# Rescheduling of maxima chunks, filler steps and Pool work, with more score banks near the end and the Wo high half on ScalarE

A Trainium2 kernel in raw Bass, reviewed for correctness before it was run.

## The reference

~~~python
import numpy as np
import jax
import jax.numpy as jnp
def _softmax(x, axis=-1):
    return jax.nn.softmax(x, axis=axis)
def _gelu(x):
    return jax.nn.gelu(x, approximate=True)
def _silu(x):
    return jax.nn.silu(x)
def _sigmoid(x):
    return jax.nn.sigmoid(x)
def _layernorm(x, axis=-1, eps=1e-05):
    m = jnp.mean(x, axis=axis, keepdims=True)
    v = jnp.var(x, axis=axis, keepdims=True)
    return (x - m) / jnp.sqrt(v + eps)
def _scatter_add(tgt, idx, src, axis=0):
    return tgt.at[idx].add(src)
def _segment_sum(src, seg, n):
    return jax.ops.segment_sum(src, seg, n)
kernel_name = 'mk_seq_postln_d1_jaxref_r8_7c0e26'
def setup_inputs(seed: int=0):
    np.random.seed(seed)
    _w = jnp.asarray
    def _L0_attn_setup():
        import jax, jax.numpy as jnp
        import numpy as np
        B, T, D = (1, 256, 512)
        H, G = (32, 8)
        HD = D // H
        REP = H // G
        KV_DIM = 2 * HD * G
        key = jax.random.key(seed)
        k0, k1, k2, k3 = jax.random.split(key, 4)
        x = jax.random.normal(k0, (B, T, D), dtype=jnp.float32)
        Wq = jax.random.normal(k1, (D, D), dtype=jnp.float32) * 0.02
        Wkv = jax.random.normal(k2, (D, KV_DIM), dtype=jnp.float32) * 0.02
        Wo = jax.random.normal(k3, (D, D), dtype=jnp.float32) * 0.02
        bo = jnp.zeros((D,), dtype=jnp.float32)
        return {'x': x, 'Wq': Wq, 'Wkv': Wkv, 'Wo': Wo, 'bo': bo}
    _L0_attn_in = _L0_attn_setup()
    def _L0_ffn_setup():
        import jax, jax.numpy as jnp
        import numpy as np
        B_, S, D_IN, D_OUT = (4, 256, 512, 512)
        N, RANK, ALPHA = (8, 16, 32)
        SCALE = ALPHA / RANK
        key = jax.random.key(seed)
        kx, ka, kb, kw, kbias = jax.random.split(key, 5)
        x = jax.random.normal(kx, (B_, S, D_IN), dtype=jnp.float32)
        lora_A = jax.random.normal(ka, (N, RANK, D_IN), dtype=jnp.float32) * (1.0 / np.sqrt(D_IN))
        lora_B = jax.random.normal(kb, (N, D_OUT, RANK), dtype=jnp.float32) * (1.0 / np.sqrt(RANK))
        W = jax.random.normal(kw, (D_OUT, D_IN), dtype=jnp.float32) * (1.0 / np.sqrt(D_IN))
        bias = jax.random.normal(kbias, (D_OUT,), dtype=jnp.float32) * 0.01
        lora_weights = jnp.full((N,), 1.0 / N, dtype=jnp.float32)
        return {'x': x, 'lora_A': lora_A, 'lora_B': lora_B, 'W': W, 'bias': bias, 'lora_weights': lora_weights}
    _L0_ffn_in = _L0_ffn_setup()
    _d = {'L0_attn_x': _L0_attn_in['x'], 'L0_attn_Wq': _L0_attn_in['Wq'], 'L0_attn_Wkv': _L0_attn_in['Wkv'], 'L0_attn_Wo': _L0_attn_in['Wo'], 'L0_attn_bo': _L0_attn_in['bo'], 'L0_ffn_lora_A': _L0_ffn_in['lora_A'], 'L0_ffn_lora_B': _L0_ffn_in['lora_B'], 'L0_ffn_W': _L0_ffn_in['W'], 'L0_ffn_bias': _L0_ffn_in['bias'], 'L0_ffn_lora_weights': _L0_ffn_in['lora_weights']}
    _x0 = _d['L0_attn_x']
    _d['L0_attn_x'] = jax.random.normal(jax.random.fold_in(jax.random.key(seed), 1), (1, 1024, 512), dtype=_x0.dtype)
    del _x0
    return _d
def reference(L0_attn_x, L0_attn_Wq, L0_attn_Wkv, L0_attn_Wo, L0_attn_bo, L0_ffn_lora_A, L0_ffn_lora_B, L0_ffn_W, L0_ffn_bias, L0_ffn_lora_weights):
    def _L0_attn_ref(x, Wq, Wkv, Wo, bo):
        import jax, jax.numpy as jnp
        import numpy as np
        B, T, D = (1, 256, 512)
        H, G = (32, 8)
        HD = D // H
        REP = H // G
        KV_DIM = 2 * HD * G
        b, t, d = x.shape
        q = jnp.dot(x, Wq).reshape(b, t, H, HD).transpose(0, 2, 1, 3)
        kv = jnp.dot(x, Wkv).reshape(b, t, G, 2, HD).transpose(2, 3, 0, 1, 4)
        k, v = (kv[:, 0], kv[:, 1])
        k = jnp.broadcast_to(k[:, :, None], (G, b, REP, t, HD)).reshape(b, H, t, HD)
        v = jnp.broadcast_to(v[:, :, None], (G, b, REP, t, HD)).reshape(b, H, t, HD)
        scores = jnp.einsum('bhqd,bhkd->bhqk', q, k)
        causal = jnp.triu(jnp.ones((t, t), dtype=bool), 1)
        scores = jnp.where(causal[None, None], -jnp.inf, scores)
        weights = jax.nn.softmax(scores * (1.0 / HD ** 0.5), axis=-1)
        ctx = jnp.einsum('bhqk,bhkd->bhqd', weights, v)
        ctx = ctx.transpose(0, 2, 1, 3).reshape(b, t, d)
        return jnp.dot(ctx, Wo) + bo
    def _L0_ffn_ref(x, lora_A, lora_B, W, bias, lora_weights):
        import jax, jax.numpy as jnp
        import numpy as np
        B_, S, D_IN, D_OUT = (4, 256, 512, 512)
        N, RANK, ALPHA = (8, 16, 32)
        SCALE = ALPHA / RANK
        h = jnp.einsum('bsd,nrd->nbsr', x, lora_A)
        coef = (SCALE * lora_weights)[:, None, None]
        lora_out = jnp.einsum('nbsr,nor->bso', h, lora_B * coef)
        base = jnp.einsum('bsd,od->bso', x, W) + bias
        return base + lora_out
    x = L0_attn_x
    x = _layernorm(x + _L0_attn_ref(x, L0_attn_Wq, L0_attn_Wkv, L0_attn_Wo, L0_attn_bo), axis=-1)
    x = _layernorm(x + _L0_ffn_ref(x, L0_ffn_lora_A, L0_ffn_lora_B, L0_ffn_W, L0_ffn_bias, L0_ffn_lora_weights), axis=-1)
    return x
_drawn_inputs = setup_inputs
def setup_inputs(seed=0):
    import zlib
    import numpy as np
    out = dict(_drawn_inputs(seed))
    spreads = {'L0_attn_bo': (0.0, 0.1), 'L0_ffn_lora_weights': (0.125, 0.2)}
    factors = {'L0_attn_Wq': 8.0, 'L0_attn_Wkv': 3.362, 'L0_attn_Wo': 3.759, 'L0_ffn_bias': 8.0}
    for name, (base, spread) in spreads.items():
        noise = np.random.default_rng([zlib.crc32(name.encode()), seed]).standard_normal(out[name].shape)
        drawn = base * np.exp(spread * noise) if base else spread * noise
        out[name] = jnp.asarray(drawn.astype(out[name].dtype))
    for name, factor in factors.items():
        out[name] = (out[name] * factor).astype(out[name].dtype)
    return out
~~~

## The kernel before

This version passed the check below.

Parts that the change does not touch are left out, as marked.

~~~python
import numpy as np
import concourse.bass as bass
from concourse import mybir
from contextlib import ExitStack
F32 = mybir.dt.float32
F32R = mybir.dt.float32r
BF16 = mybir.dt.bfloat16
ACT = mybir.ActivationFunctionType
ALU = mybir.AluOpType
AX = mybir.AxisListType.X
P = 128
LOWEST = -3.0e38
EPS = 1e-5
ONE_ONE = float(np.array([0x3F803F80], np.uint32).view(np.float32)[0])
ALPHA = 32
def postln_kernel(nc, x, wq, wkv, wo, bo, lora_a, lora_b, w, bias, lora_w, out):
    _, T, D = x.shape
    N_LORA, RANK, _ = lora_a.shape
    HD = 16
    H = D // HD
    G = wkv.shape[1] // (2 * HD)
    REP = H // G
    NC = D // P
    NT = T // P
    HT = T // 2
    TB = HT // P
    KD = G * HD
    HC = P // HD
    SCALE = 1.0 / HD ** 0.5
    LORA_SCALE = ALPHA / RANK
    assert KD == P and N_LORA * RANK == P and D == HT == 512 and REP == 4 and NC == TB == 4
    NPART = 3
    ROWS = 6 * HD
    NROW = ROWS + NPART
    NU = 2 * G
    CYCLES = [(u, kb) for u in range(NU) for kb in range(TB * (1 + u // G))]
    FIRST = [CYCLES.index((u, 0)) for u in range(NU)]
    NCYC = len(CYCLES)
    LEAD = 3
    SLOTS = 5
    NP_BUF = 3
    def half_of(u):
        return u // G
    def heads_per_bank(width):
        return min(REP, HT // width) if width <= HT // 2 else 1
    def heads_in_banks(width):
        n = heads_per_bank(width)
        return [range(j, j + n) for j in range(0, REP, n)]
    CHUNKS = []
    for u in range(NU):
        for qb in range(TB):
            if half_of(u):
                CHUNKS += [(u, qb, 0, range(j, j + 1)) for j in range(REP)]
            CHUNKS += [(u, qb, 1, heads) for heads in heads_in_banks((qb + 1) * P)]
    UNIT_CHUNKS = [sum(1 for ch in CHUNKS if ch[0] < u) for u in range(NU + 1)]
    def chunk_cost(ch):
        _, qb, own, heads = ch
        if not own:
            return 65 + HT
        return len(heads) * (65 + P) + (65 + len(heads) * qb * P if qb else 0)
    COST = [0]
    for ch in CHUNKS:
        COST.append(COST[-1] + chunk_cost(ch))
    def chunks_due(c):
        level = FIRST[G] - LEAD
        if c + LEAD >= NCYC:
            return len(CHUNKS)
        if c >= level:
            v, o = CYCLES[c + LEAD]
            a, b, part = COST[UNIT_CHUNKS[v + 1]], COST[UNIT_CHUNKS[min(NU, v + 2)]], o / (2 * TB)
        else:
            a, b, part = COST[UNIT_CHUNKS[START_UNITS]], COST[UNIT_CHUNKS[G + 1]], c / level
        due = a + (b - a) * part
        return sum(1 for x in COST[1:] if x <= due + 1)
    START_UNITS = 2
    def chunks_of_cycle(c):
        lot = range(chunks_due(c), chunks_due(c + 1))
        return [lot[len(lot) * q // 4:len(lot) * (q + 1) // 4] for q in range(4)]
    def rows_cycle(u):
        return FIRST[u] - LEAD if u else -1
    ROWS_AT = {rows_cycle(u): u for u in range(1, NU)}
    def score_width(cyc):
        u, kb = CYCLES[cyc]
        return HT - max(0, kb - TB * half_of(u)) * P
    SCORE_BANKS = [0]
    for c in range(NCYC):
        SCORE_BANKS.append(SCORE_BANKS[-1] + len(heads_in_banks(score_width(c))))
    PLAN_A = [(("xT", 0, c), 0) for c in range(NC)]
    PLAN_A += [(("K", 0, 0), 0), (("Q", 0, 0), 0), (("V", 0, 0), 0), (("Q", 0, 1), 0), (("VT", 0, 0), 0)]
    PLAN_A += [(("xT", 1, c), 0) for c in range(NC)]
    PLAN_A += [(("Q", 0, 2), 5), (("K", 1, 0), 11), (("V", 1, 0), 15), (("Q", 0, 3), 20), (("VT", 1, 0), 22)]
    JOBS = [job for job, _ in PLAN_A]
    NJOB_A = len(JOBS)
    ROWS0_AFTER = 15
    LATER = [("Q", 1, c) for c in range(NC)] + [("bT", 0, 0)] + [("WE", 0, c) for c in range(NC)]
    JOBS += LATER
    JOB = {job: n for n, job in enumerate(JOBS)}
    RING = 4
    BY_ACT = ("V", "VT")
    PROJ = [j for j in JOBS if j[0] in ("K", "Q")]
    PROJ_A = sum(1 for j in JOBS[:NJOB_A] if j in PROJ)
    def chunks_of_job(n, part):
        before, due = PLAN_A[n - 1][1] if n else 0, PLAN_A[n][1]
        a, b = (before + (max(before, due) - before) * p // 3 for p in (part, part + 1))
        return range(a, b)
    def nth(job, kinds):
        return sum(1 for j in JOBS[:JOB[job] + 1] if j[0] in kinds)
    DVE_KINDS = ("xT", "K", "Q", "bT", "WE")
    HIGH_KINDS = ("xT", "K", "Q", "WE")
    STEPS = [(kind, b, 0) for b in range(TB) for kind in ("T1a", "T1b", "T2", "WO", "T3", "FF")]
    FILL = {2 * n: job for n, job in enumerate(LATER)}
    FILL.update({FIRST[G] + 2 * (n + 1): job for n, job in enumerate(STEPS)})
    assert max(FILL) < NCYC - 2 and not set(FILL) & set(ROWS_AT)
    B0 = TB
    TAIL = [("T1", 0), ("T1", 1), ("T2", 0), ("T2", 1), ("T1", 2), ("WO", 0), ("T1", 3), ("T2", 2), ("WO", 1),
            ("T2", 3), ("WO", 2), ("T3", 0), ("WO", 3), ("T3", 1), ("FF", 0), ("T3", 2), ("FF", 1), ("T3", 3),
            ("FF", 2), ("FF", 3)]
    TAIL_DVE = [("T1", 0), ("T1", 1), ("T2", 0), ("T2", 1), ("T1", 2), ("WO", 0), ("T1", 3), ("N1", 0), ("T2", 2),
                ("WO", 1), ("T2", 3), ("N1", 1), ("WO", 2), ("T3", 0), ("N1", 2), ("WO", 3), ("T3", 1), ("N1", 3),
                ("FF", 0), ("T3", 2), ("N2", 0), ("FF", 1), ("T3", 3), ("N2", 1), ("FF", 2), ("N2", 2), ("FF", 3),
                ("N2", 3)]
    TAIL_POOL = [("root", 0), ("bias", 0), ("root", 1), ("bias", 1), ("root", 2), ("root", 3), ("root", 0),
                 ("bias", 2), ("root", 1), ("bias", 3), ("root", 2), ("root", 3)]
    def tail_bank(kind, i):
        return {"T1": 2 * (i % 2), "T2": 4 + i % 2, "T3": 4 + i % 2, "WO": 6 + i % 2, "FF": i}[kind]
    ctx = ExitStack()
    with ctx:
        def sb(name, shape, dt=F32):
            return ctx.enter_context(nc.sbuf_tensor(name, shape, dt))
        def sem(name):
            return ctx.enter_context(nc.semaphore(name))
        MAX_BANKS, ST_BANKS = 3, 3
        X = sb("X", [P, NT, D])
        RAW = sb("RAW", [P, NU, HT])
        wq_raw = RAW[:, G:G + 4, :]
        w_raw = RAW[:, G:G + 4, :]
        wo_raw = RAW[:, G + 4:G + 8, :]
        XT = sb("XT", [P, 2, NC, T], F32R)
        WE = XT[:, 0, :, 0:D]
        WEL = XT[:, 1, :, 0:D]
        CT = XT[:, :, :, D:D + 2 * P].rearrange("p a c (b t) -> p b a c t", b=2)
        X1T = XT[:, :, :, D + 2 * P:D + 4 * P].rearrange("p a c (b t) -> p b a c t", b=2)
        WQ = sb("WQ", [P, 2, NC, D + 2 * KD], F32R)
        QS = sb("QS", [P, SLOTS, REP, HT], BF16)
        KS = sb("KS", [P, G, T], BF16)
        VX = sb("VX", [P, NT, G, 2 * HD])
        PB = sb("PB", [P, NP_BUF, REP, HT])
# ... lines 148 to 151 left out
        mask = sb("mask", [P, P])
        scrap = sb("scrap", [P, 2 * REP, P])
        coef = sb("coef", [P, N_LORA])
        MX = sb("MX", [P, 2, TB, REP, 3])
        NM = sb("NM", [P, 2, TB, REP])
        NM2 = sb("NM2", [P, 2, TB, REP])
        NMP = sb("NMP", [P, 2, TB, NPART, REP], BF16)
        NMR = sb("NMR", [P, 2, HT], BF16)
# ... lines 160 to 164 left out
        TC = sb("TC", [P, 9, D])
        CTX = [TC[:, 0, :], TC[:, 1, :]]
        X1 = [TC[:, 2, :], TC[:, 3, :]]
        X1B = [TC[:, 4, :], TC[:, 5, :]]
        OUT = [TC[:, 6, :], TC[:, 7, :]]
        Y = TC[:, 8, :]
        a_raw, bT = TC[:, 0, :], TC[:, 8, :]
        b_raw = TC[:, 1, :].rearrange("p (c n r) -> p c n r", c=NC, n=N_LORA)
        wkv_raw = TC[:, 2:4, :].rearrange("p a n -> p (a n)").rearrange("p (c n) -> p c n", c=NC)
# ... lines 174 to 177 left out
        PS = ctx.enter_context(nc.psum_tensor("PS", [P, 8, 512], F32))
        PV_BANK, MISC = 6, 7
        scr_q = nc.dram_tensor("scr_q", (2, NC, NPART, P, HT), BF16).ap()
        scr_k = nc.dram_tensor("scr_k", (2, NPART, KD, HT), BF16).ap()
        x_in = [[sem(f"x_in{h}{c}") for c in range(NC)] for h in range(2)]
        wkv_in, wq_in, ab_in, w_in, wo_in, bo_in = (sem(n) for n in (
            "wkv_in", "wq_in", "ab_in", "w_in", "wo_in", "bo_in"))
        consts = sem("consts")
        job_done = sem("job_done")
        job_freed = sem("job_freed")
        v_read = sem("v_read")
        act_copied = sem("act_copied")
        wk_split = sem("wk_split")
        wv_high, wv_split = sem("wv_high"), sem("wv_split")
        wq_high, wq_split = sem("wq_high"), sem("wq_split")
        b_scaled, wo_split = sem("b_scaled"), sem("wo_split")
        rest_split = sem("rest_split")
        parts_ready = sem("parts_ready")
        parts_out = [sem(f"parts_out{b}") for b in range(2)]
        ks_in = [sem(f"ks_in{h}") for h in range(2)]
        qs_in = [sem(f"qs_in{s}") for s in range(SLOTS)]
        max_scores = sem("max_scores")
        max_read = sem("max_read")
        nm_parts = sem("nm_parts")
        nm_turned = sem("nm_turned")
        nm_rows = sem("nm_rows")
        nm_in = sem("nm_in")
        scores = sem("scores")
        probs = sem("probs")
        masked = sem("masked")
        pv_done = sem("pv_done")
        raw_out = sem("raw_out")
        xr_ready = sem("xr_ready")
        dve_step, pool_step = sem("dve_step"), sem("pool_step")
        t1_done, t2_done, wo_done, t3_done, ffn_done = (sem(n) for n in (
            "t1_done", "t2_done", "wo_done", "t3_done", "ffn_done"))
        ctx_ready, ct_hi, ct_ready = sem("ctx_ready"), sem("ct_hi"), sem("ct_ready")
        ln_var, ln_root = sem("ln_var"), sem("ln_root")
        y1_read, x1_ready, x1_hi, x1t_ready = (sem(n) for n in ("y1_read", "x1_ready", "x1_hi", "x1t_ready"))
        x1b_ready, y2_read, out_ready = sem("x1b_ready"), sem("y2_read"), sem("out_ready")
        out_done = [sem(f"out_done{b}") for b in range(2)]
        def score_bank(e):
            return MAX_BANKS + e % ST_BANKS
        def job_bank(n):
            return PS[:, 3 + n % RING if n < NJOB_A else MISC, :]
        def freed(job):
            kind, b, _ = job
            if kind == "rows":
                return nm_rows, b + 1
            if kind in ("T1a", "T1b"):
                return ctx_ready, 2 * b + (2 if kind == "T1b" else 1)
            if kind in ("T2", "WO", "T3", "FF"):
                return {"T2": ct_ready, "WO": y1_read, "T3": x1t_ready, "FF": y2_read}[kind], b + 1
            if kind in BY_ACT:
                return v_read, nth(job, BY_ACT)
            return job_freed, nth(job, DVE_KINDS)
        MISC_ORDER = [("rows", 0, 0)] + [FILL[c] if c in FILL else ("rows", ROWS_AT[c], 0)
                                         for c in range(NCYC) if c in FILL or c in ROWS_AT]
        def blocks(bank):
            return bank.rearrange("p (c t) -> p c t", c=NC)
        def wq_part(half, k):
            return WQ[:, half, :, k * P:(k + 1) * P].rearrange("p c (d j) -> p c d j", d=HD)
        def wq_part_raw(k):
            return wq_raw[:, :, k * P:(k + 1) * P].rearrange("p c (j d) -> p c d j", d=HD)
# ... lines 242 to 245 left out
        def _(sp):
            for c in range(NC):
                sp.dma_start(X[:, 0:TB, c * P:(c + 1) * P], x_v[0][:, :, c * P:(c + 1) * P]).then_inc(x_in[0][c], 16)
            sp.dma_start(wkv_raw, wkv.rearrange("(c p) n -> p c n", p=P)).then_inc(wkv_in, 16)
            sp.dma_start(wq_raw, wq.rearrange("(c p) n -> p c n", p=P)).then_inc(wq_in, 16)
            for c in range(NC):
                sp.dma_start(X[:, TB:NT, c * P:(c + 1) * P], x_v[1][:, :, c * P:(c + 1) * P]).then_inc(x_in[1][c], 16)
            sp.dma_start(bo_bc, bo.partition_broadcast(P)).then_inc(bo_in, 16)
            sp.dma_start(bias_bc[:, :], bias.partition_broadcast(P)).then_inc(bo_in, 16)
            def parts_to_dram(n):
                kind, h, c = PROJ[n]
                sp.wait_ge(parts_ready, n + 1)
                dst = scr_k[h] if kind == "K" else scr_q[h, c]
                sp.dma_start(dst.rearrange("a p t -> p a t"), parts[:, n % 2, :, :])\
                    .then_inc(parts_out[n % 2], 16)
# ... lines 261 to 270 left out
            def load_queries(u):
# ... lines 272 to 274 left out
                if u >= SLOTS:
                    sp.wait_ge(scores, SCORE_BANKS[FIRST[u - SLOTS + 1]])
                parts_landed(PROJ.index(("Q", h, c)))
                row = 0
# ... lines 279 to 291 left out
            for n in range(PROJ_A):
# ... lines 293 to 299 left out
                if n == 2:
                    sp.dma_start(wo_raw, wo.rearrange("(c p) n -> p c n", p=P)).then_inc(wo_in, 16)
                    sp.wait_ge(wq_split, NC)
                    sp.dma_start(w_raw, w.rearrange("(c p) n -> p c n", p=P)).then_inc(w_in, 16)
# ... lines 304 to 328 left out
        def _(pool):
            step = [0]
            def link(ins):
                step[0] += 1
                ins.then_inc(pool_step, 1)
                pool.wait_ge(pool_step, step[0])
            def constant(ins, n):
                ins.then_inc(consts, 1)
                pool.wait_ge(consts, n)
            def low_part(n):
                pool.wait_ge(rest_split, n + 1)
                s = n % 2
                nc.gpsimd.tensor_tensor(parts[:, s, 2, :], rest[:, s, :], parts[:, s, 1, :], ALU.subtract)\
                    .then_inc(parts_ready, 1)
            link(nc.gpsimd.memset(ident[:, :], 0.0))
            constant(nc.gpsimd.affine_select(out=ident[:, :], in_=ident[:, :], compare_op=ALU.not_equal, fill=1.0,
                                             base=0, pattern=[[-1, P]], channel_multiplier=1), 1)
            link(nc.gpsimd.memset(mask[:, :], 0.0))
            constant(nc.gpsimd.affine_select(out=mask[:, :], in_=mask[:, :], compare_op=ALU.is_ge, fill=LOWEST,
                                             base=0, pattern=[[-1, P]], channel_multiplier=1), 2)
            constant(nc.gpsimd.memset(MX[:, :, :, :], LOWEST), 3)
            constant(nc.gpsimd.tensor_copy(ident_bf[:, :], ident[:, :]), 4)
            link(nc.gpsimd.memset(minus_half[:, :], -0.5))
            def wq_low(k):
                pool.wait_ge(wq_high, k + 1)
                nc.gpsimd.tensor_tensor(wq_part(1, k), wq_part_raw(k), wq_part(0, k).bitcast(F32),
                                        ALU.subtract).then_inc(wq_split, 1)
            wq_low(0)
            low_part(0)
            wq_low(1)
            low_part(1)
            wq_low(2)
            wq_low(3)
            constant(nc.gpsimd.memset(VX[:, :, :, HD:2 * HD], 1.0), 5)
            constant(nc.gpsimd.memset(KS[ROWS:NROW, :, :].rearrange("p g t -> p (g t)").bitcast(F32), ONE_ONE), 6)
            for n in range(2, PROJ_A):
                low_part(n)
            pool.wait_ge(ab_in, 16 * (NC + 2))
            for c in range(NC):
                nc.gpsimd.tensor_tensor(b_raw[:, c, :, :], b_raw[:, c, :, :],
                                        coef[:, :].unsqueeze(2).broadcast_to([P, N_LORA, RANK]),
                                        ALU.mult).then_inc(b_scaled, 1)
            pool.wait_ge(bo_in, 32)
            def residual_input(b):
                pool.wait_ge(job_done, JOB[("xT", 1, NC - 1)] + 1)
                nc.gpsimd.tensor_tensor(X[:, b, :], X[:, b, :], bo_bc, ALU.add).then_inc(xr_ready, 1)
            def split_wo(c):
                pool.wait_ge(wo_in, 16)
                pool.wait_ge(job_done, JOB[("Q", 1, NC - 1)] + 1)
                link(nc.gpsimd.tensor_copy(WQ[:, 0, c, 0:D], wo_raw[:, c, :]))
                nc.gpsimd.tensor_tensor(WQ[:, 1, c, 0:D], wo_raw[:, c, :], WQ[:, 0, c, 0:D].bitcast(F32),
                                        ALU.subtract).then_inc(wo_split, 1)
            roots = [0]
            def root():
                n = roots[0]
                roots[0] += 1
                pool.wait_ge(ln_var, n + 1)
                nc.gpsimd.tensor_tensor(rstd[:, n % 4:n % 4 + 1], mv[:, n % 4, 1:2], minus_half[:, 0:1], ALU.pow)\
                    .then_inc(ln_root, 1)
            def add_bias(b):
                pool.wait_ge(x1_ready, b + 1)
                if b >= 2:
                    pool.wait_ge(y2_read, b - 1)
                nc.gpsimd.tensor_tensor(X1B[b % 2], X1[b % 2], bias_bc[:, :], ALU.add).then_inc(x1b_ready, 1)
            for cyc, (u, kb) in enumerate(CYCLES):
                d = kb - TB * half_of(u)
                if d >= 0:
                    for pair in range(2):
                        pool.wait_ge(probs, SCORE_BANKS[cyc] + -(-(2 * pair + 2) // heads_per_bank(score_width(cyc))))
                        blk = PB[:, cyc % NP_BUF, 2 * pair:2 * pair + 2, d * P:(d + 1) * P]
                        nc.gpsimd.affine_select(out=blk, in_=blk, compare_op=ALU.is_ge, fill=0.0, base=0,
                                                pattern=[[0, 2], [1, P]], channel_multiplier=-1)\
                            .then_inc(masked, 1)
                if FILL.get(cyc) in PROJ:
                    low_part(PROJ.index(FILL[cyc]))
                if u < G and kb == 1:
                    residual_input(u)
                if G - NC <= u < G and kb == 3:
                    split_wo(u - (G - NC))
                if cyc - 1 in FILL and FILL[cyc - 1][0] == "WO":
                    add_bias(FILL[cyc - 1][1])
                if cyc in FILL and FILL[cyc][0] in ("WO", "FF"):
                    root()
            for kind, i in TAIL_POOL:
                if kind == "root":
                    root()
                else:
                    add_bias(B0 + i)
        @block.scalar
        def _(act):
            def act_job(n):
                kind, h, c = JOBS[n]
                if kind == "bT":
                    return
                act.wait_ge(job_done, n + 1)
                if kind == "V":
                    nc.scalar.activation(vT, job_bank(n), ACT.Copy).then_inc(v_read, 1)
                elif kind == "VT":
                    nc.scalar.activation(VX[:, h * TB:(h + 1) * TB, :, 0:HD],
                                         job_bank(n).rearrange("p (b g d) -> p b g d", b=TB, d=HD), ACT.Copy)\
                        .then_inc(v_read, 1)
                elif kind == "xT":
                    half = slice(h * HT, (h + 1) * HT)
                    nc.scalar.activation(XT[:, 0, c, half], job_bank(n), ACT.Copy).then_inc(act_copied, 1)
                elif kind == "WE":
                    nc.scalar.activation(WE[:, c, :], job_bank(n), ACT.Copy).then_inc(act_copied, 1)
                else:
                    m = PROJ.index((kind, h, c))
                    if m >= 2:
                        act.wait_ge(parts_out[m % 2], 16 * (m // 2))
                    nc.scalar.activation(parts[:, m % 2, 0, :], job_bank(n), ACT.Copy).then_inc(act_copied, 1)
            def turn_rows(u):
                act.wait_ge(nm_turned, u + 1)
                if u >= 2:
                    act.wait_ge(nm_in, 16 * NPART * (u - 1))
                nc.scalar.activation(NMR[0:NPART * REP, u % 2, :], PS[0:NPART * REP, MISC, :], ACT.Copy)\
                    .then_inc(nm_rows, 1)
            def evacuate(u):
                last = FIRST[u + 1] if u + 1 < NU else NCYC
                act.wait_ge(pv_done, last)
                if u >= G + 4:
                    act.wait_ge(wo_split, NC)
                nc.scalar.activation(RAW[:, u, :], PS[:, PV_BANK, :], ACT.Copy).then_inc(raw_out, 1)
            def context_high(b, bank):
                act.wait_ge(t2_done, b + 1)
                if b >= 2:
                    act.wait_ge(wo_done, b - 1)
                nc.scalar.activation(CT[:, b % 2, 0, :, :], blocks(PS[:, bank, :]), ACT.Copy).then_inc(ct_hi, 1)
            def x1_high(b, bank):
                act.wait_ge(t3_done, b + 1)
                if b >= 2:
                    act.wait_ge(ffn_done, b - 1)
                nc.scalar.activation(X1T[:, b % 2, 0, :, :], blocks(PS[:, bank, :]), ACT.Copy).then_inc(x1_hi, 1)
            def wq_high_half(k):
                act.wait_ge(wq_in, 16)
                nc.scalar.activation(wq_part(0, k), wq_part_raw(k), ACT.Copy).then_inc(wq_high, 1)
            for n in range(NJOB_A):
                act_job(n)
                if n == NC - 1:
                    act.wait_ge(wkv_in, 16)
                    nc.scalar.activation(WQ[:, 0, :, D + KD:D + 2 * KD].rearrange("p c (g d) -> p c g d", d=HD),
                                         wkv_v[:, :, 1, :, :], ACT.Copy).then_inc(wv_high, 1)
                    wq_high_half(0)
                    wq_high_half(1)
                if n == NC + 1:
                    wq_high_half(2)
                    wq_high_half(3)
                if n == ROWS0_AFTER:
                    turn_rows(0)
            for cyc, (u, kb) in enumerate(CYCLES):
                d = max(0, kb - TB * half_of(u))
                if cyc >= NP_BUF:
                    act.wait_ge(pv_done, cyc - NP_BUF + 1)
                for k, heads in enumerate(heads_in_banks(HT - d * P)):
                    e = SCORE_BANKS[cyc] + k
                    act.wait_ge(scores, e + 1)
                    nc.scalar.activation(PB[:, cyc % NP_BUF, heads[0]:heads[-1] + 1, d * P:HT],
                                         PS[:, score_bank(e), 0:len(heads) * (HT - d * P)]
                                         .rearrange("p (j t) -> p j t", j=len(heads)),
                                         ACT.Exp, scale=SCALE).then_inc(probs, 1)
                if kb == 0 and u:
                    evacuate(u - 1)
                kind, b, _ = job = FILL.get(cyc, ("", 0, 0))
                if job in JOB:
                    act_job(JOB[job])
                if kind == "T2":
                    context_high(b, MISC)
                if kind == "T3":
                    x1_high(b, MISC)
                if cyc in ROWS_AT:
                    turn_rows(ROWS_AT[cyc])
            evacuate(NU - 1)
            for kind, i in TAIL:
                if kind == "T2":
                    context_high(B0 + i, tail_bank(kind, i))
                if kind == "T3":
                    x1_high(B0 + i, tail_bank(kind, i))
        @block.vector
        def _(dve):
            step = [0]
            def link(ins):
                step[0] += 1
                ins.then_inc(dve_step, 1)
                dve.wait_ge(dve_step, step[0])
            turn = [0]
            def chunk_max(n):
                u, qb, own, heads = CHUNKS[n]
                j0, j1 = heads[0], heads[-1] + 1
                part = MX[:, u % 2, qb, :, :]
                bank = PS[:, n % MAX_BANKS, :]
                dve.wait_ge(max_scores, n + 1)
                if not own:
                    nc.vector.tensor_reduce(part[:, j0:j1, 0:1], bank, AX, ALU.max).then_inc(max_read, 1)
                    return
                width = (qb + 1) * P
                bank = bank[:, 0:len(heads) * width].rearrange("p (j t) -> p j t", t=width)
                if qb:
                    nc.vector.tensor_reduce(part[:, j0:j1, 1:2], bank[:, :, 0:qb * P], AX, ALU.max)
                for j in heads:
                    turn[0] = (turn[0] + 1) % (2 * REP)
                    last = nc.vector.tensor_tensor_reduce(
                        out=scrap[:, turn[0], :], in0=bank[:, j - j0, qb * P:width], in1=mask[:, :], scale=1.0,
                        scalar=LOWEST, op0=ALU.add, op1=ALU.max, accum_out=part[:, j, 2:3])
                last.then_inc(max_read, 1)
                if n + 1 == UNIT_CHUNKS[u + 1]:
                    finish_maxima(u)
            def finish_maxima(u):
                par = u % 2
                dve.wait_ge(max_read, UNIT_CHUNKS[u + 1])
                link(nc.vector.tensor_reduce(NM[:, par, :, :], MX[:, par, :, :, :], AX, ALU.max, negate=True))
                if u >= 2:
# ... lines 540 to 546 left out
            def dve_job(n):
# ... lines 548 to 551 left out
                if kind == "bT":
                    dve.wait_ge(job_done, n + 1)
                else:
                    dve.wait_ge(act_copied, nth(JOBS[n], HIGH_KINDS))
# ... lines 556 to 566 left out
                elif kind == "bT":
                    nc.vector.tensor_scalar(bT, bank, LORA_SCALE, None, ALU.mult).then_inc(job_freed, 1)
                elif kind == "WE":
                    nc.vector.tensor_tensor(WEL[:, c, :], bank, WE[:, c, :].bitcast(F32), ALU.subtract)\
# ... lines 571 to 693 left out
        def _(pe):
            def chunk_scores(n):
# ... lines 696 to 703 left out
                if n >= MAX_BANKS:
                    pe.wait_ge(max_read, n - MAX_BANKS + 1)
                for k, j in enumerate(heads):
                    last = nc.tensor.matmul(PS[:, n % MAX_BANKS, k * width:(k + 1) * width],
                                            QS[0:ROWS, u % SLOTS, j, qb * P:(qb + 1) * P],
                                            KS[0:ROWS, g, k0:k0 + width], start=True, stop=True)
                last.then_inc(max_scores, 1)
            def misc_free(job):
                k = MISC_ORDER.index(job)
                if k:
# ... lines 714 to 730 left out
            def pe_job(n, part):
# ... lines 732 to 757 left out
                elif kind == "bT":
                    if part == 0:
                        pe.wait_ge(b_scaled, NC)
                    for cc in third(part, NC):
                        last = nc.tensor.transpose(bank[:, cc * P:(cc + 1) * P],
                                                   b_raw[:, cc, :, :].rearrange("p n r -> p (n r)"), ident[:, :])
                elif kind == "WE":
                    if part == 0:
                        pe.wait_ge(w_in, 16)
                        pe.wait_ge(*freed(("bT", 0, 0)))
                    for k in third(part, 1 + NC):
                        o = k - 1
# ... lines 770 to 774 left out
                if part == 2:
                    last.then_inc(job_done, 1)
            def pe_step(kind, b, bank, part):
                h, qb = divmod(b, TB)
# ... lines 779 to 787 left out
                elif kind in ("T2", "T3"):
                    if part == 0:
                        pe.wait_ge(*((ctx_ready, 2 * b + 2) if kind == "T2" else (x1_ready, b + 1)))
                    src = (CTX if kind == "T2" else X1)[b % 2]
                    for c in third(part, NC):
# ... lines 793 to 795 left out
                elif kind == "WO":
                    if part == 0:
                        pe.wait_ge(ct_ready, b + 1)
                        pe.wait_ge(wo_split, NC)
                    last = halves(bank, lambda a, c: CT[:, b % 2, a, c, :], lambda a, c: WQ[:, a, c, 0:D], part)
                    done = wo_done
                else:
                    if part == 0:
                        pe.wait_ge(x1t_ready, b + 1)
                        pe.wait_ge(*freed(("WE", 0, NC - 1)))
                    last = halves(bank, lambda a, c: X1T[:, b % 2, a, c, :],
                                  lambda a, c: (WEL if a else WE)[:, c, :], part)
                    done = ffn_done
                if part == 2:
                    last.then_inc(done, 1)
            pe.wait_ge(consts, 1)
            for n in range(NJOB_A):
# ... lines 813 to 816 left out
                if n == ROWS0_AFTER:
                    turn_maxima(0)
            for job in JOBS[NJOB_A - RING:NJOB_A]:
                pe.wait_ge(*freed(job))
            pe.wait_ge(consts, 6)
            def filler(cyc, part):
                if cyc not in FILL:
                    return
                kind, b, _ = job = FILL[cyc]
                if job in JOB:
                    pe_job(JOB[job], part)
                else:
                    if part == 0:
                        misc_free(job)
                    pe_step(kind, b, MISC, part)
            def accumulate(cyc):
                u, kb = CYCLES[cyc]
                d = kb - TB * half_of(u)
                if d >= 0:
                    diag = sum(1 for v, k in CYCLES[:cyc + 1] if k >= TB * half_of(v))
                    pe.wait_ge(masked, 2 * diag)
                pe.wait_ge(probs, SCORE_BANKS[cyc + 1])
                d = max(d, 0)
                if kb == 0 and u:
                    pe.wait_ge(raw_out, u)
                n_kb = TB * (1 + half_of(u))
                for j in range(REP):
                    last = nc.tensor.matmul(PS[32 * j:32 * j + 32, PV_BANK, d * P:HT], VX[:, kb, u % G, :],
                                            PB[:, cyc % NP_BUF, j, d * P:HT], start=(kb == 0),
                                            stop=(kb == n_kb - 1))
                last.then_inc(pv_done, 1)
            def head_scores(cyc, j):
                u, kb = CYCLES[cyc]
                d = max(0, kb - TB * half_of(u))
                width = HT - d * P
                k, place = divmod(j, heads_per_bank(width))
                e = SCORE_BANKS[cyc] + k
                if place == 0 and e >= ST_BANKS:
                    pe.wait_ge(probs, e - ST_BANKS + 1)
                last = nc.tensor.matmul(PS[:, score_bank(e), place * width:(place + 1) * width],
                                        KS[0:NROW, u % G, kb * P:(kb + 1) * P],
                                        QS[0:NROW, u % SLOTS, j, d * P:HT], start=True, stop=True)
                if place == heads_per_bank(width) - 1:
                    last.then_inc(scores, 1)
            for cyc, (u, kb) in enumerate(CYCLES):
                if kb == 0:
                    pe.wait_ge(nm_in, 16 * NPART * (u + 1))
                for j, lot in enumerate(chunks_of_cycle(cyc)):
                    for n in lot:
                        chunk_scores(n)
                    head_scores(cyc, j)
# ... lines 868 to 871 left out
                filler(cyc, 2)
                if cyc in ROWS_AT:
                    turn_maxima(ROWS_AT[cyc])
            accumulate(NCYC - 1)
            pe.wait_ge(max_read, len(CHUNKS))
            pe.wait_ge(probs, SCORE_BANKS[NCYC])
            pe.wait_ge(*freed(MISC_ORDER[-1]))
            for kind, i in TAIL:
                b = B0 + i
                bank = tail_bank(kind, i)
                if kind == "T1":
                    for k, half in enumerate(("T1a", "T1b")):
                        if i >= 2:
                            pe.wait_ge(ctx_ready, 2 * (b - 2) + k + 1)
                        for part in range(3):
                            pe_step(half, b, bank + k, part)
                    continue
                if kind in ("T2", "T3") and i >= 2:
                    pe.wait_ge(*freed((kind, b - 2, 0)))
                if kind == "T3" and i < 2:
                    pe.wait_ge(*freed(("T2", b + 2, 0)))
                if kind == "WO" and i >= 2:
                    pe.wait_ge(*freed((kind, b - 2, 0)))
# ... lines 895 to 898 left out
_INS = ["L0_attn_x", "L0_attn_Wq", "L0_attn_Wkv", "L0_attn_Wo", "L0_attn_bo", "L0_ffn_lora_A", "L0_ffn_lora_B",
        "L0_ffn_W", "L0_ffn_bias", "L0_ffn_lora_weights"]
_OUTS = [((1, 1024, 512), "float32")]
def kernel(**inputs):
# ... lines 903 to 908 left out
    for name in _INS:
        a = _np.ascontiguousarray(inputs[name])
        arrays[f"in_{name}_dram"] = a
        args.append(nc.dram_tensor(f"in_{name}_dram", a.shape, _mybir.dt.from_np(a.dtype), kind="ExternalInput").ap())
    for i, (shape, dtype) in enumerate(_OUTS):
        dt = _mybir.dt.from_np(_np.dtype(dtype))
        args.append(nc.dram_tensor(f"out_{i}_dram", shape, dt, kind="ExternalOutput").ap())
# ... lines 916 to 920 left out
~~~

## The change

The change evens out load between TensorE, VectorE, GpSimd and ScalarE in the attention loop. Score chunks for the row maxima are spread by a cost model of PE and DVE time per cycle, and the first-half output steps are spaced 15 cycles per block. GpSimd jobs move to cycles where their inputs should already be ready, and ScalarE makes the rounded high half of Wo. Once all maxima are read, the three maxima banks join the score ring, giving six score banks.

~~~diff
--- before.py
+++ after.py
@@ -60,23 +60,8 @@
         return len(heads) * (65 + P) + (65 + len(heads) * qb * P if qb else 0)
     COST = [0]
     for ch in CHUNKS:
         COST.append(COST[-1] + chunk_cost(ch))
-    def chunks_due(c):
-        level = FIRST[G] - LEAD
-        if c + LEAD >= NCYC:
-            return len(CHUNKS)
-        if c >= level:
-            v, o = CYCLES[c + LEAD]
-            a, b, part = COST[UNIT_CHUNKS[v + 1]], COST[UNIT_CHUNKS[min(NU, v + 2)]], o / (2 * TB)
-        else:
-            a, b, part = COST[UNIT_CHUNKS[START_UNITS]], COST[UNIT_CHUNKS[G + 1]], c / level
-        due = a + (b - a) * part
-        return sum(1 for x in COST[1:] if x <= due + 1)
-    START_UNITS = 2
-    def chunks_of_cycle(c):
-        lot = range(chunks_due(c), chunks_due(c + 1))
-        return [lot[len(lot) * q // 4:len(lot) * (q + 1) // 4] for q in range(4)]
     def rows_cycle(u):
         return FIRST[u] - LEAD if u else -1
     ROWS_AT = {rows_cycle(u): u for u in range(1, NU)}
     def score_width(cyc):
@@ -95,8 +80,9 @@
     LATER = [("Q", 1, c) for c in range(NC)] + [("bT", 0, 0)] + [("WE", 0, c) for c in range(NC)]
     JOBS += LATER
     JOB = {job: n for n, job in enumerate(JOBS)}
     RING = 4
+    BLOCK_CYCLES = 15
     BY_ACT = ("V", "VT")
     PROJ = [j for j in JOBS if j[0] in ("K", "Q")]
     PROJ_A = sum(1 for j in JOBS[:NJOB_A] if j in PROJ)
     def chunks_of_job(n, part):
@@ -108,10 +94,57 @@
     DVE_KINDS = ("xT", "K", "Q", "bT", "WE")
     HIGH_KINDS = ("xT", "K", "Q", "WE")
     STEPS = [(kind, b, 0) for b in range(TB) for kind in ("T1a", "T1b", "T2", "WO", "T3", "FF")]
     FILL = {2 * n: job for n, job in enumerate(LATER)}
-    FILL.update({FIRST[G] + 2 * (n + 1): job for n, job in enumerate(STEPS)})
-    assert max(FILL) < NCYC - 2 and not set(FILL) & set(ROWS_AT)
+    for n, job in enumerate(STEPS):
+        b, k = divmod(n, 6)
+        c = FIRST[G] + 2 + BLOCK_CYCLES * b + (0, 2, 4, 6, 9, 11)[k]
+        FILL[c + 1 if c in ROWS_AT else c] = job
+    assert len(FILL) == len(LATER + STEPS) and max(FILL) < NCYC - 2 and not set(FILL) & set(ROWS_AT)
+    assert list(FILL) == sorted(FILL)
+    POOL_AT = {c + 1: [("low", PROJ.index(job))] for c, job in FILL.items() if job in PROJ}
+    for b in range(TB):
+        POOL_AT.setdefault(4 * b + 9, []).append(("x", b))
+        POOL_AT.setdefault(4 * b + 11, []).append(("wo", b))
+        POOL_AT.setdefault(FIRST[G] + b, []).append(("x", TB + b))
+        c = [c for c, job in FILL.items() if job == ("WO", b, 0)][0] + 2
+        while (c - FIRST[G]) % (2 * TB) not in (0, 1, 2):
+            c += 1
+        POOL_AT.setdefault(c, []).append(("bias", b))
+    WO_HIGH_AT = [4 * c + 9 for c in range(NC)]
+    PE_FILL = {"T1a": 520, "T1b": 520, "T2": 520, "T3": 520, "bT": 520, "WE": 1700}
+    DVE_FILL = {"T1a": 700, "T1b": 700, "T2": 600, "T3": 600, "bT": 600, "WE": 600, "Q": 950, "WO": 1850, "FF": 1850}
+    def pe_time(c):
+        kind = FILL[c][0] if c in FILL else None
+        return REP * score_width(c) * (1 + 1.1) / 2.4 + (PE_FILL.get(kind, 2600) if kind else 0)
+    def dve_time(c):
+        return DVE_FILL[FILL[c - 1][0]] if c - 1 in FILL else 0
+    def level(chunks, cycles):
+        total = COST[chunks[-1] + 1] - COST[chunks[0]]
+        low, high = 0.0, 2.0
+        for _ in range(40):
+            ratio = (low + high) / 2
+            room = [max(0.0, (ratio * pe_time(c) - dve_time(c)) / (1 - CHUNK_PE * ratio)) for c in cycles]
+            low, high = (low, ratio) if sum(room) > total else (ratio, high)
+        done, due = 0.0, []
+        for r in room:
+            done += r
+            due.append(sum(1 for n in chunks if COST[n + 1] - COST[chunks[0]] <= done + 1))
+        due[-1] = len(chunks)
+        return [chunks[0] + d for d in due]
+    CHUNK_PE = 0.4
+    START_UNITS = 2
+    TURN = FIRST[G] - LEAD
+    DUE = [UNIT_CHUNKS[START_UNITS]]
+    DUE += level(range(UNIT_CHUNKS[START_UNITS], UNIT_CHUNKS[G + 1]), range(TURN))
+    DUE += level(range(UNIT_CHUNKS[G + 1], len(CHUNKS)), range(TURN, FIRST[NU - 1] - LEAD))
+    DUE += [len(CHUNKS)] * (NCYC + 1 - len(DUE))
+    for u in range(1, NU):
+        for c in range(rows_cycle(u), NCYC):
+            DUE[c] = max(DUE[c], UNIT_CHUNKS[u + 1])
+    def chunks_of_cycle(c):
+        lot = range(DUE[c], DUE[c + 1])
+        return [lot[len(lot) * q // 4:len(lot) * (q + 1) // 4] for q in range(4)]
     B0 = TB
     TAIL = [("T1", 0), ("T1", 1), ("T2", 0), ("T2", 1), ("T1", 2), ("WO", 0), ("T1", 3), ("T2", 2), ("WO", 1),
             ("T2", 3), ("WO", 2), ("T3", 0), ("WO", 3), ("T3", 1), ("FF", 0), ("T3", 2), ("FF", 1), ("T3", 3),
             ("FF", 2), ("FF", 3)]
@@ -128,8 +161,10 @@
         def sb(name, shape, dt=F32):
             return ctx.enter_context(nc.sbuf_tensor(name, shape, dt))
         def sem(name):
             return ctx.enter_context(nc.semaphore(name))
+        WIDE_CYCLE = NCYC - TB * 2 - LEAD + 1
+        WIDE = SCORE_BANKS[WIDE_CYCLE]
         MAX_BANKS, ST_BANKS = 3, 3
         X = sb("X", [P, NT, D])
         RAW = sb("RAW", [P, NU, HT])
         wq_raw = RAW[:, G:G + 4, :]
@@ -189,9 +224,10 @@
         act_copied = sem("act_copied")
         wk_split = sem("wk_split")
         wv_high, wv_split = sem("wv_high"), sem("wv_split")
         wq_high, wq_split = sem("wq_high"), sem("wq_split")
-        b_scaled, wo_split = sem("b_scaled"), sem("wo_split")
+        b_scaled = sem("b_scaled")
+        wo_high, wo_split = sem("wo_high"), sem("wo_split")
         rest_split = sem("rest_split")
         parts_ready = sem("parts_ready")
         parts_out = [sem(f"parts_out{b}") for b in range(2)]
         ks_in = [sem(f"ks_in{h}") for h in range(2)]
@@ -216,9 +252,9 @@
         y1_read, x1_ready, x1_hi, x1t_ready = (sem(n) for n in ("y1_read", "x1_ready", "x1_hi", "x1t_ready"))
         x1b_ready, y2_read, out_ready = sem("x1b_ready"), sem("y2_read"), sem("out_ready")
         out_done = [sem(f"out_done{b}") for b in range(2)]
         def score_bank(e):
-            return MAX_BANKS + e % ST_BANKS
+            return MAX_BANKS + e % ST_BANKS if e < WIDE else (e - WIDE) % (MAX_BANKS + ST_BANKS)
         def job_bank(n):
             return PS[:, 3 + n % RING if n < NJOB_A else MISC, :]
         def freed(job):
             kind, b, _ = job
@@ -372,11 +408,9 @@
             def residual_input(b):
                 pool.wait_ge(job_done, JOB[("xT", 1, NC - 1)] + 1)
                 nc.gpsimd.tensor_tensor(X[:, b, :], X[:, b, :], bo_bc, ALU.add).then_inc(xr_ready, 1)
             def split_wo(c):
-                pool.wait_ge(wo_in, 16)
-                pool.wait_ge(job_done, JOB[("Q", 1, NC - 1)] + 1)
-                link(nc.gpsimd.tensor_copy(WQ[:, 0, c, 0:D], wo_raw[:, c, :]))
+                pool.wait_ge(wo_high, c + 1)
                 nc.gpsimd.tensor_tensor(WQ[:, 1, c, 0:D], wo_raw[:, c, :], WQ[:, 0, c, 0:D].bitcast(F32),
                                         ALU.subtract).then_inc(wo_split, 1)
             roots = [0]
             def root():
@@ -398,18 +432,14 @@
                         blk = PB[:, cyc % NP_BUF, 2 * pair:2 * pair + 2, d * P:(d + 1) * P]
                         nc.gpsimd.affine_select(out=blk, in_=blk, compare_op=ALU.is_ge, fill=0.0, base=0,
                                                 pattern=[[0, 2], [1, P]], channel_multiplier=-1)\
                             .then_inc(masked, 1)
-                if FILL.get(cyc) in PROJ:
-                    low_part(PROJ.index(FILL[cyc]))
-                if u < G and kb == 1:
-                    residual_input(u)
-                if G - NC <= u < G and kb == 3:
-                    split_wo(u - (G - NC))
-                if cyc - 1 in FILL and FILL[cyc - 1][0] == "WO":
-                    add_bias(FILL[cyc - 1][1])
-                if cyc in FILL and FILL[cyc][0] in ("WO", "FF"):
+                        if pair == 0 and cyc - 1 in FILL and FILL[cyc - 1][0] in ("WO", "FF"):
+                            root()
+                elif cyc - 1 in FILL and FILL[cyc - 1][0] in ("WO", "FF"):
                     root()
+                for job in POOL_AT.get(cyc, []):
+                    {"low": low_part, "x": residual_input, "wo": split_wo, "bias": add_bias}[job[0]](job[1])
             for kind, i in TAIL_POOL:
                 if kind == "root":
                     root()
                 else:
@@ -461,8 +491,12 @@
                 nc.scalar.activation(X1T[:, b % 2, 0, :, :], blocks(PS[:, bank, :]), ACT.Copy).then_inc(x1_hi, 1)
             def wq_high_half(k):
                 act.wait_ge(wq_in, 16)
                 nc.scalar.activation(wq_part(0, k), wq_part_raw(k), ACT.Copy).then_inc(wq_high, 1)
+            def wo_high_half(c):
+                act.wait_ge(wo_in, 16)
+                act.wait_ge(job_done, JOB[("Q", 1, NC - 1)] + 1)
+                nc.scalar.activation(WQ[:, 0, c, 0:D], wo_raw[:, c, :], ACT.Copy).then_inc(wo_high, 1)
             for n in range(NJOB_A):
                 act_job(n)
                 if n == NC - 1:
                     act.wait_ge(wkv_in, 16)
@@ -496,8 +530,10 @@
                 if kind == "T3":
                     x1_high(b, MISC)
                 if cyc in ROWS_AT:
                     turn_rows(ROWS_AT[cyc])
+                if cyc in WO_HIGH_AT:
+                    wo_high_half(WO_HIGH_AT.index(cyc))
             evacuate(NU - 1)
             for kind, i in TAIL:
                 if kind == "T2":
                     context_high(B0 + i, tail_bank(kind, i))
@@ -850,10 +886,17 @@
                 d = max(0, kb - TB * half_of(u))
                 width = HT - d * P
                 k, place = divmod(j, heads_per_bank(width))
                 e = SCORE_BANKS[cyc] + k
-                if place == 0 and e >= ST_BANKS:
-                    pe.wait_ge(probs, e - ST_BANKS + 1)
+                if place == 0:
+                    if WIDE <= e < WIDE + MAX_BANKS:
+                        pe.wait_ge(max_read, len(CHUNKS))
+                    elif e >= WIDE + MAX_BANKS + ST_BANKS:
+                        pe.wait_ge(probs, e - MAX_BANKS - ST_BANKS + 1)
+                    elif e >= WIDE:
+                        pe.wait_ge(probs, WIDE)
+                    elif e >= ST_BANKS:
+                        pe.wait_ge(probs, e - ST_BANKS + 1)
                 last = nc.tensor.matmul(PS[:, score_bank(e), place * width:(place + 1) * width],
                                         KS[0:NROW, u % G, kb * P:(kb + 1) * P],
                                         QS[0:NROW, u % SLOTS, j, d * P:HT], start=True, stop=True)
                 if place == heads_per_bank(width) - 1:
~~~

## The check

The check is the build for the chip, then a run in the instruction-level simulator with its race detector on. The run must end, and the outputs must be finite and agree with the reference within bounds. The ways it can end:

A. it passes
B. a data race: two accesses to the same memory (SBUF, PSUM or DRAM) that nothing orders, a PSUM bank conflict among them
C. a semaphore race: a wait that different increments can meet, or an increment or clear that is not ordered with a wait and can change what the wait sees
D. deadlock or hang: instructions wait on each other for ever, whether the build finds the cycle, the simulator stops, or the run times out
E. NaN or inf turns up in an output or on the way
F. wrong values: finite, but they differ from the reference by more than the check allows
G. a read of memory that was never written or still holds another tile's data, or an access out of bounds
H. the build refuses the kernel: no space, an operand or instruction that the hardware rules do not allow, or a check of the builder such as low-precision accumulation
I. the chip stops the program with an error

## The review, before the run

**Sizes.** NU=16, NCYC=96, FIRST[8]=32, 304 chunks. ROWS_AT is 1, 5, …, 29, 37, …, 85. FILL steps land on 34,36,38,40,43,46 / 49,51,54,55,58,60 / 64,66,68,70,73,75 / 79,81,83,86,88,90. All are distinct, sorted and below 94, so both asserts hold. DUE has 1+29+56+11=97 entries, enough for `DUE[c + 1]` at c=95.

**Wide score ring.** WIDE is the first bank number of cycle 86, and DUE[85]=304, so no chunk is issued after cycle 84.
- e=WIDE..+2 take banks 0–2 after `pe.wait_ge(max_read, len(CHUNKS))`.
- e=WIDE+3..+5 take banks 3–5 after `probs >= WIDE`.
- Later e waits for `e - 5`, which is exactly the exp of e-6 in the same bank.
- ScalarE uses the same `score_bank(e)`. PV bank 6 and MISC bank 7 are untouched.

By the Trainium skill's PSUM page, two engines in one bank and quadrant collide. These waits separate them.

**Wo split.** ScalarE waits `wo_in` and `job_done` of Q(1,3) before writing WQ high, at cycles 9, 13, 17, 21. Pool's `split_wo` waits `wo_high, c + 1` at 11, 15, 19, 23, so it inherits both waits. PE still waits `wo_split, NC`, and `evacuate` still guards RAW 12–15. Safe; `wq_high_half` has the same form.

**Pool roots.** Eight roots run in cycles 41, 47, 56, 61, 71, 76, 87, 91, in the same order as WO/FF, so `n % 4` still matches. In diagonal cycles the root follows pair 0. In 47, 71 and 87 all four heads share one bank, so that pair needs every head score of the cycle. If PE needed DVE chunk reads there while DVE waited for `ln_root`, the kernel would hang.

The leveller's ratio comes to about 0.857. Then `ratio * pe_time - 1850` is negative at 41, 47, 56, 61, 71 and 76, so those cycles get no chunks. The `UNIT_CHUNKS` floors add chunks only to cycles 36, 44 and 52. Cycle 87 is past the last chunk. No loop.

**Other Pool work.** `low` runs at 1, 3, 5, 7, and those at 1 and 3 precede the `parts_out` waits of ScalarE at 4 and 6. `x` is done for b=0..3 by cycle 21, before WO at 40, and for the rest by 35. `bias` falls at 42, 57, 72, 88, off the diagonal and before each FF.

**Query slots.** Unit u's chunks need unit u-5's scores finished. Starts are unit 5 at cycle 8 (needs ≥4), 6 at 12 (≥8), 7 at 14 (≥12), 8 at 17 (≥16), 13 at 60 (≥40), 15 at 75 (≥56). All fit.

**Least trust: two tight spots that depend on DVE and SP code not shown.**
- T2 of block 1 is at 54 and its WO at 55, the first adjacent FILL cycles. WO waits for `ct_ready`, so DVE must finish T2's job before any cycle-55 chunk that PE issues after WO's first part. Cycle 55 has five chunks, with none of its four lots empty. A DVE job at the end of cycle 54 or the start of 55 is safe. One behind a chunk that PE issues after WO's first part would deadlock.
- Unit 7's last chunk and unit 8's first both fall in cycle 17. `finish_maxima(7)` presumably waits for the turn of unit 5, at the end of PE cycle 17. That turn needs MISC freed from WE3 (cycle 16) by DVE. SP must also load unit 8's queries before it waits for unit 5's rows.

`dve_time` charges `FILL[c - 1]` to cycle c, which suggests early placement. The natural SP order is rows(4), queries(8), rows(5). Both spots then hold.

**Numerics and build.** The arithmetic is unchanged except which engine rounds Wo. One semaphore is added. Every FILL kind has a DVE_FILL entry, and `1 - 0.4*ratio` stays positive.

A 67%, B 3%, C 1%, D 23%, E 0.5%, F 2%, G 1.5%, H 1.5%, I 0.5%

Forecast: A.

## The result

The version passed the check.

## An earlier try

An earlier version of this change failed with a data race:

~~~text
RaceCondition: Single-core race (core 0)
READ(TC) without proper synchronization with prior op WRITE(TC) which is Pool instruction #115, but this READ is only synchronized with Pool instructions through #114.
Prior Instruction I-487 :  PL TensorTensor wait:S[x1_ready]>=1 out=[dt.float32@TC_set+2048:[[4608, 128], [1, 512]]] in=[dt.float32@TC_set+1024:[[4608, 128], [1, 512]], dt.float32@bias_bc_set:[[512, 128], [1, 512]]] op=AluOpType.add  update:S[x1b_ready]++1
Current Instruction I-489 :  PL TensorTensor wait:S[job_done]>=13 out=[dt.float32@X_set+2560:[[4096, 128], [1, 512]]] in=[dt.float32@X_set+2560:[[4096, 128], [1, 512]], dt.float32@TC_set+2048:[[4608, 128], [1, 512]]] op=AluOpType.add  update:S[xr_ready]++1
~~~

From that version to this one:

~~~diff
--- before.py
+++ after.py
@@ -95,28 +95,28 @@
     HIGH_KINDS = ("xT", "K", "Q", "WE")
     STEPS = [(kind, b, 0) for b in range(TB) for kind in ("T1a", "T1b", "T2", "WO", "T3", "FF")]
     FILL = {2 * n: job for n, job in enumerate(LATER)}
     for n, job in enumerate(STEPS):
         b, k = divmod(n, 6)
         c = FIRST[G] + 2 + BLOCK_CYCLES * b + (0, 2, 4, 6, 9, 11)[k]
         FILL[c + 1 if c in ROWS_AT else c] = job
     assert len(FILL) == len(LATER + STEPS) and max(FILL) < NCYC - 2 and not set(FILL) & set(ROWS_AT)
     assert list(FILL) == sorted(FILL)
-    POOL_AT = {c: [("low", PROJ.index(job))] for c, job in FILL.items() if job in PROJ}
+    POOL_AT = {c + 1: [("low", PROJ.index(job))] for c, job in FILL.items() if job in PROJ}
     for b in range(TB):
-        POOL_AT.setdefault(4 * b + 1, []).append(("x", b))
-        POOL_AT.setdefault(FIRST[G] + 8 * b + 2, []).append(("x", TB + b))
-        POOL_AT.setdefault(FIRST[G] + (0, 1, 3, 8)[b], []).append(("wo", b))
+        POOL_AT.setdefault(4 * b + 9, []).append(("x", b))
+        POOL_AT.setdefault(4 * b + 11, []).append(("wo", b))
+        POOL_AT.setdefault(FIRST[G] + b, []).append(("x", TB + b))
         c = [c for c, job in FILL.items() if job == ("WO", b, 0)][0] + 2
         while (c - FIRST[G]) % (2 * TB) not in (0, 1, 2):
             c += 1
         POOL_AT.setdefault(c, []).append(("bias", b))
-    WO_HIGH_AT = [FIRST[G] - 2 * NC + 2 * c for c in range(NC)]
+    WO_HIGH_AT = [4 * c + 9 for c in range(NC)]
     PE_FILL = {"T1a": 520, "T1b": 520, "T2": 520, "T3": 520, "bT": 520, "WE": 1700}
     DVE_FILL = {"T1a": 700, "T1b": 700, "T2": 600, "T3": 600, "bT": 600, "WE": 600, "Q": 950, "WO": 1850, "FF": 1850}
     def pe_time(c):
         kind = FILL[c][0] if c in FILL else None
         return REP * score_width(c) * (1 + 1.1) / 2.4 + (PE_FILL.get(kind, 2600) if kind else 0)
     def dve_time(c):
         return DVE_FILL[FILL[c - 1][0]] if c - 1 in FILL else 0
     def level(chunks, cycles):
         total = COST[chunks[-1] + 1] - COST[chunks[0]]
~~~

## Which parts matter

Each of these was run through the same check:

- the change without its part at lines 220 to 378 (from `return MAX_BANKS + e % ST_BANKS`) of the kernel before: failed with a data race ("PsumBankConflict: PSUM bank conflict (core 0): PE WRITE(PS) and the earlier Activation READ(PS) both use PSUM bank 4, partitions 0-31, and nothing orders them: the earlier instruction is Activation instruction #343 and engine PE is only synchronized with Activation instructions through #342. Two engines may not access one 2048-byte PSUM bank within the same 32-partition quadrant at the same time, reads included and whether or not their bytes overlap (here partitions 0-127 on Activation and 0-127 on PE): the bank is one single-ported RAM per partition and")
- the change without its part at lines 500 to 855 (from `evacuate(NU - 1)`) of the kernel before: deadlocked ("DeadlockException: Deadlock detected! / simulate(): machine quiescent with 24 timeline(s) still parked — deadlock: /   core 0 I-159: parked on SemWait { wait: SyncWait { sync_type: semaphore, id: 142, ant_name: Some("nm_rows"), wait_mode: sem_ge_imm, wait_value: Some(5), wait_reg: None }, receive_overhead_ns: 0 }")

## Why

**Score banks near the end.** This is the riskiest part. Each of the first eight units uses 11 score banks and each later unit 27. Unit 14's cycles 80–85 use 24, so `WIDE` is 88 + 6·27 + 24 = 274. Three claims must hold.

- e = 274..276 go to banks 0–2, which DVE reads for the row maxima. `pe.wait_ge(max_read, len(CHUNKS))` waits for all 304 reads. `DUE[85]` is already 304, so no maxima matmul follows cycle 84.
- e = 277..279 go to banks 3–5, last used by e = 271..273. `pe.wait_ge(probs, WIDE)` covers exps 0..273.
- From e = 280, `pe.wait_ge(probs, e - MAX_BANKS - ST_BANKS + 1)` covers the exp of e-6, the last user of the same bank.

The tail uses these banks again, behind the older line `pe.wait_ge(probs, SCORE_BANKS[NCYC])`.

The new waits need the new map. With the old map and the new waits, the run reported a conflict on bank 4. Score bank 274 would then land in bank 3 + 274 % 3 = 4, whose last reader is exp 271. The wait before e = 274 is only on `max_read`, and the wait before e = 273 covers exps through 270. That is one ScalarE instruction short, as the message says (#343 against #342).

**The Wo split.** ScalarE rounds the high part at cycles 9, 13, 17, 21 and increments `wo_high`. Pool subtracts at 11, 15, 19, 23 behind `pool.wait_ge(wo_high, c + 1)`. In these cycles Pool's mask step also waits on `probs` of its own cycle, which ScalarE raises after the copy. This probably explains why the run that also restored the old `split_wo` reported the PSUM conflict and no race on WQ.

The other reduced run drops ScalarE's call to `wo_high_half`, so nothing increments `wo_high`.

- Pool parks at cycle 11 after 24 `masked` increments, before the masks of cycle 12.
- `accumulate(12)` needs `masked` ≥ 26. PE appears to run it in cycle 13, one cycle late, as `accumulate(NCYC - 1)` after the loop suggests.
- `turn_maxima(4)` stands at the end of PE's cycle 13, and ScalarE's `turn_rows(4)` waits for it before raising `nm_rows` to 5.
- The parked wait is on exactly `nm_rows` ≥ 5. I-159 is probably SP, since Pool's I-487 in the earlier try is numbered much later and SP's code is emitted first.

That run also removes the new waits in `head_scores`, but it stops long before cycle 86, so it says nothing about them.

**bo_bc and X1B share storage.** The earlier try decides this place. Its message puts the operand of `residual_input` at TC+2048, which is `TC[:, 4, :]`, the same as `X1B[0]`. The write is `add_bias(0)` (x1_ready>=1, input TC+1024 = `X1[0]`). The read is `residual_input(5)` (X+2560 = block 5, job_done>=13).

In that try ("x", 5) fell at 32 + 8 + 2 = 42. `bias` 0 also falls at 42 (WO 0 at 40, plus 2) and was appended first. So the `bo` broadcast would already have been overwritten when blocks 5 to 7 read it. A semaphore alone would not have cured that; the reads had to come before that write.

Now `POOL_AT.setdefault(FIRST[G] + b, []).append(("x", TB + b))` puts them at 32–35, before the write at 42. The version before kept them all in `u < G`, below cycle 32.

**Pool roots.** Eight roots keep WO/FF order, so the `n % 4` slots still match. The pass shows that running the five in diagonal cycles between the two mask pairs closes no loop.

**Not settled.** Not run: the present version with only the `head_scores` waits removed, with `low` back at its own cycle, or with a different `BLOCK_CYCLES`. How much margin remains for the adjacent T2 and WO steps at 54 and 55 is not shown.

## On a chip

On a chip, the PSUM page of the Trainium skill says a missed bank order can end in an error status with wrong data, so the wide ring's waits matter as much there. Whether ScalarE rounds Wo to float32r just as GpSimd did rests on nothing shown, and so do the cycle costs in `PE_FILL` and `DVE_FILL`.

## The review in hindsight

The forecast was right. The step that decided it was the ring count: e=WIDE..+2 behind `max_read`, the next three behind `probs >= WIDE`, then e-6. The reduced run confirms that the new waits need the new map, since the old map with the new waits fails at bank 4.

The claim that `split_wo` waits on `wo_high` and so inherits ScalarE's waits also holds. The deadlock with ScalarE's calls removed shows Pool depends on that semaphore.

One real gap remains. The review wrote that `x` is done "for the rest by 35" and that `bias` falls at "42, 57, 72, 88", but tied `x` only to WO and `bias` only to the diagonal and FF. It did not ask whether the buffer `add_bias` writes is also the `bo_bc` that `residual_input` reads, whose definition is among the lines left out. In this kernel that order is what separates the pass from the earlier race, and the review held both numbers without comparing them.

Its two doubtful places, T2 next to WO at 54 and 55 and unit 8's first chunk in cycle 17, both hold in the run. The 23% on a deadlock was a fair price for them.

## What to carry to other kernels

When jobs move between cycles, list the storage behind every operand and compare the last reader's new place with the first writer's, even when both run on one engine. When a bank ring changes size, redo the reuse distance of map and waits together: looser waits without the matching map can fall short by one instruction. When an engine takes over half of a job, check that the new semaphore is raised on every trip for which it is awaited.
